# A change to a kernel

A Trainium2 kernel in raw Bass. Each change is traced through the code before it is run; then its result is given, and at the end why.

## The inputs

The reference program's inputs, by name, type and shape:

~~~text
L0_attn_x: float32 [8, 512, 128]
L0_attn_Wq: float32 [1024, 128]
L0_attn_Wk: float32 [1024, 128]
L0_attn_Wv: float32 [1024, 128]
L0_attn_Wo: float32 [128, 1024]
L0_attn_bo: float32 [128]
L0_attn_q_scale: float32 [16, 1, 64]
L0_attn_k_scale: float32 [16, 1, 64]
L0_ffn_proj_w: float32 [8, 128]
L0_ffn_proj_b: float32 [8]
L0_ffn_expert_bias: float32 [8]
L0_ffn_fc1_w: float32 [8, 256, 128]
L0_ffn_fc1_b: float32 [8, 256]
L0_ffn_fc2_w: float32 [8, 128, 256]
L0_ffn_fc2_b: float32 [8, 128]
L0_ffn_sh1_w: float32 [512, 128]
L0_ffn_sh1_b: float32 [512]
L0_ffn_sh2_w: float32 [128, 512]
L0_ffn_sh2_b: float32 [128]
L0_c: float32 [8, 128]
L0_wmod: float32 [128, 768]
~~~

## The kernel

This version passes the check below. Parts that the changes do not touch are left out, as marked.

~~~python
from contextlib import ExitStack
import concourse.bass as bass
from concourse import mybir
P = 128
ALU = mybir.AluOpType
ACT = mybir.ActivationFunctionType
AX = mybir.AxisListType
F32 = mybir.dt.float32
F32R = mybir.dt.float32r
I32 = mybir.dt.int32
U32 = mybir.dt.uint32
LN_EPS = 1e-5
# ... lines 13 to 23 left out
def rsqrt_guess(nc, out, half, x, done):
    nc.vector.tensor_scalar(half, x, -0.5, None, ALU.mult)
    nc.vector.tensor_scalar(out.bitcast(I32), x.bitcast(I32), -0.5, RSQRT_MAGIC, ALU.mult, ALU.add).then_inc(done, 1)
def rsqrt_newton(nc, pool, out, half, tmp, c15, step, done):
    for k in range(3):
        if k:
            pool.wait_ge(step, done + 4 * k)
        nc.gpsimd.tensor_tensor(tmp, out, out, ALU.mult).then_inc(step, 1)
        pool.wait_ge(step, done + 4 * k + 1)
        nc.gpsimd.tensor_tensor(tmp, tmp, half, ALU.mult).then_inc(step, 1)
        pool.wait_ge(step, done + 4 * k + 2)
        nc.gpsimd.tensor_tensor(tmp, tmp, c15, ALU.add).then_inc(step, 1)
        pool.wait_ge(step, done + 4 * k + 3)
        nc.gpsimd.tensor_tensor(out, out, tmp, ALU.mult).then_inc(step, 1)
NEWTON_OPS = 12
def adaln_attention_moe(nc, x, Wq, Wk, Wv, Wo, bo, q_scale, k_scale, proj_w, proj_b, expert_bias,
                        fc1_w, fc1_b, fc2_w, fc2_b, sh1_w, sh1_b, sh2_w, sh2_b, c, wmod, out):
    B, N, C = x.shape
    H, DH = q_scale.shape[0], q_scale.shape[2]
    E, EH = fc1_b.shape
    SH = sh1_b.shape[0]
    NT = N // P
    HP = H // 2
    TT = B * NT
    T = B * N
    CAP = -(-(-(-T * EXPERTS_PER_TOKEN // E)) * CAP_NUM // CAP_DEN)
    S_TILES = 2 * NT
    assert C == P and DH == 64 and N == 512 and HP % 4 == 0 and EH == 2 * P and SH % P == 0
    x_tok = x.rearrange("b (t p) c -> p (b t) c", p=P)
    out_tok = out.rearrange("b (t p) c -> b p t c", p=P)
    with ExitStack() as whole:
# ... lines 55 to 60 left out
            def sem(name):
                return scope.enter_context(nc.semaphore(name))
            return sb, pb, sem
        sb, pb, sem = alloc(whole)
        x1_all = sb("x1_all", [P, TT, C])
        h2_all = sb("h2_all", [P, T])
        z_all = sb("z_all", [P, TT, E])
        ident = sb("ident", [P, P])
# ... lines 69 to 73 left out
        bank = [pb(f"bank{i}") for i in range(3)]
        T2 = pb("T2", (P, 2, 512))
        bank += [T2[:, 0], T2[:, 1]] + [pb(f"bank{i}") for i in range(5, 8)]
        operands = sb("operands", [P, 16 * N], F32R)
        parts = operands[:, 0:8 * N].rearrange("p (a k n) -> p a k n", a=2, k=4)
        wqkv_h = operands[:, 8 * N:8 * N + 3 * H * DH].rearrange("p (n c) -> p n c", n=3)
        h2_h, h2_l = operands[:, 0:T], operands[:, T:2 * T]
        probsT = sb("probsT", [P, 2, 2, NT, N])
        TILES = SH // P + E * (EH // P)
        SHT = SH // P
# ... lines 84 to 87 left out
        gate_rows = free[:, 0:E * N].rearrange("p (e n) -> p e n", e=E)
        y_sum, yT = free[:, E * N:(E + 1) * N], free[:, (E + 1) * N:(E + 2) * N]
        assert 2 * T <= 16 * N and 2 * TILES * P <= 4 * NT * N and (E + 2) * N <= 4 * NT * N
# ... lines 91 to 99 left out
        PER_ROWS = 32 // E
# ... lines 101 to 129 left out
        earlier = rt_tile("earlier", (P, P))
# ... lines 131 to 139 left out
        EARLY, LATE = slice(0, TT - NT), slice(TT - NT, TT)
        steps = [0]
        def link(dve, instruction, wait=True):
# ... lines 143 to 150 left out
        def sigmoid_exp(some):
            nc.scalar.activation(t1[:, some], z_all[:, some], ACT.Exp, scale=-1.0).then_inc(s_sig, 1)
        def sigmoid_sum(dve, some, nth):
            dve.wait_ge(s_sig, nth)
            link(dve, nc.vector.tensor_scalar(t1[:, some], t1[:, some], 1.0, None, ALU.add))
        def sigmoid_inverse(dve, some):
            link(dve, nc.vector.reciprocal(t1[:, some], t1[:, some]))
        def add_bias(dve, some):
            n = some.stop - some.start
            link(dve, nc.vector.tensor_tensor(t1[:, some], t1[:, some],
                                              ebias_row[:].unsqueeze(1).to_broadcast([P, n, E]), ALU.add))
# ... lines 162 to 165 left out
        def by_highest(dve, some):
            link(dve, nc.vector.reciprocal(m1[:, some], m1[:, some]))
            link(dve, nc.vector.tensor_tensor(t1[:, some], t1[:, some], spread(m1, some), ALU.mult))
        def by_sum(dve, some):
            link(dve, nc.vector.reduce_sum(m1[:, some], t1[:, some], AX.X))
            link(dve, nc.vector.reciprocal(m1[:, some], m1[:, some]))
            link(dve, nc.vector.tensor_tensor(prob[:, some], t1[:, some], spread(m1, some), ALU.mult))
# ... lines 173 to 175 left out
        def rank_best(dve, some):
            link(dve, nc.vector.tensor_tensor(t2[:, some], t2[:, some], rev_all(some), ALU.mult))
# ... lines 178 to 181 left out
        def without_first(dve, some):
            link(dve, nc.vector.scalar_tensor_tensor(out=t1[:, some], in0=top1[:, some], scalar=-2.0, in1=prob[:, some],
                                                     op0=ALU.mult, op1=ALU.add))
# ... lines 185 to 189 left out
        def route_weights(dve, some):
            d = den[:, some]
            link(dve, nc.vector.tensor_tensor(d, m1[:, some], m2[:, some], ALU.add), wait=False)
            link(dve, nc.vector.scalar_tensor_tensor(out=t1[:, some], in0=top1[:, some], scalar=-1.0, in1=top2[:, some],
                                                     op0=ALU.add, op1=ALU.add))
            link(dve, nc.vector.tensor_scalar(d, d, CLIP, None, ALU.max), wait=False)
            link(dve, nc.vector.scalar_tensor_tensor(out=t2[:, some], in0=t1[:, some], scalar=1.0, in1=prob[:, some],
                                                     op0=ALU.add, op1=ALU.mult))
# ... lines 198 to 200 left out
            link(dve, nc.vector.tensor_tensor(by_place(weight, some), in_pairs(t2, some), share, ALU.mult))
            nc.vector.tensor_tensor(by_place(ranked, some), in_pairs(t1, some), by_place(weight, some),
                                    ALU.add).then_inc(routed, 1)
        def routing_constants(dve):
# ... lines 205 to 208 left out
            link(dve, nc.vector.tensor_tensor(earlier[:], earlier[:], same[:], ALU.mult))
            link(dve, nc.vector.tensor_scalar(span_of[:], span_of[:], E * (PER_ROWS - 1), None, ALU.bitwise_and))
            nc.vector.tensor_scalar(own_span[:], span_of[:], float(E), None, ALU.is_lt).then_inc(spans_made, 1)
        def high_h2(q):
            cols = slice(q * N, (q + 1) * N)
            nc.scalar.activation(h2_h[:, cols], h2_all[:, cols], ACT.Copy).then_inc(s_h2h, 1)
        def low_h2(pool, q):
            pool.wait_ge(s_h2h, q + 1)
            cols = slice(q * N, (q + 1) * N)
            nc.gpsimd.tensor_tensor(h2_l[:, cols], h2_all[:, cols], h2_h[:, cols].bitcast(F32),
                                    ALU.subtract).then_inc(s_h2l, 1)
        with ExitStack() as scope:
# ... lines 221 to 247 left out
            def tile_of(b, t):
                return x1_all[:, bass.ds(b * NT + t, 1)].rearrange("p o c -> p (o c)")
# ... lines 250 to 255 left out
            def aggregate(dve, count):
# ... lines 257 to 260 left out
                nc.vector.tensor_scalar(var_eps[:], mean_var[:, :, 1], LN_EPS, None, ALU.add).then_inc(ve_done, 1)
                nc.vector.tensor_scalar(neg_mean[:], mean_var[:, :, 0], -1.0, None, ALU.mult).then_inc(nm_done, 1)
# ... lines 263 to 265 left out
            def inverse_std(pool, count):
# ... lines 267 to 270 left out
                nc.gpsimd.tensor_tensor(ln_shift[:], neg_mean[:], rstd[:], ALU.mult).then_inc(shift_done, 1)
            def ln_rows(act, b, count):
                act.wait_ge(shift_done, count + 1)
                after(act, hlnT_ready, count)
                for t in range(NT):
                    last = nc.scalar.activation(h_ln[:, t], tile_of(b, t), ACT.Identity, scale=rstd[:, t:t + 1],
                                                bias=ln_shift[:, t:t + 1])
                last.then_inc(hln_done, 1)
            with ExitStack() as scope0:
# ... lines 280 to 303 left out
                with nc.Block() as block:
                    @block.sync
                    def _(sp):
                        for n, w in enumerate((Wq, Wk, Wv)):
                            sp.dma_start(raw[:, n], w.rearrange("(r p) c -> p r c", p=P)).then_inc(s_w[n], 16)
                            if n == 0:
                                sp.dma_start(x1_all[:, 0:NT], x_tok[:, 0:NT]).then_inc(x0_in, 16)
                        sp.dma_start(raw_o[:], Wo).then_inc(s_w[3], 16)
                        sp.dma_start(bo_col[:], bo.rearrange("(c o) -> c o", o=1)).then_inc(s_small, 16)
                        sp.dma_start(sh2b_col[:], sh2_b.rearrange("(c o) -> c o", o=1)).then_inc(s_small, 16)
                        for h in range(2):
                            sp.dma_start(qs_col[h * DH:(h + 1) * DH, :],
                                          q_scale.rearrange("(hp two) o d -> two d (hp o)", two=2)[h]).then_inc(s_small, 16)
                            sp.dma_start(ks_col[h * DH:(h + 1) * DH, :],
                                          k_scale.rearrange("(hp two) o d -> two d (hp o)", two=2)[h]).then_inc(s_small, 16)
                        sp.dma_start(projT[:], proj_w.rearrange("e c -> c e")).then_inc(s_small, 16)
                        sp.dma_start(projb_row[:], proj_b.partition_broadcast(P)).then_inc(s_small, 16)
                        sp.dma_start(ebias_row[:], expert_bias.partition_broadcast(P)).then_inc(s_small, 16)
                        sp.wait_ge(s_small, 9 * 16)
                        sp.dma_start(x1_all[:, NT:], x_tok[:, NT:]).then_inc(x_in, 16)
                    @block.gpsimd
                    def _(pool):
                        nc.gpsimd.memset(ident[:], 0.0).then_inc(s_ident, 1)
                        pool.wait_ge(s_ident, 1)
                        nc.gpsimd.affine_select(out=ident[:], in_=ident[:], compare_op=ALU.not_equal, fill=1.0,
# ... lines 329 to 341 left out
                    def _(pe):
                        pe.wait_ge(s_ident, 2)
                        for n in range(4):
                            pe.wait_ge(s_w[n], 16)
                            for half in range(2):
                                for r in range(4):
                                    chunk = 4 * half + r
                                    src = raw[:, n, chunk] if n < 3 else raw_o[:, chunk * P:(chunk + 1) * P]
                                    last = nc.tensor.transpose(bank[2 * n + half][:, r * P:(r + 1) * P], src, ident[:])
# ... lines 351 to 357 left out
                    def weight_part(parts, n, half):
                        w = parts[0] if n < 3 else parts[1]
                        flat = w[:, n] if n < 3 else w[:].rearrange("p h c -> p (h c)")
                        return flat[:, half * 512:(half + 1) * 512]
                    @block.scalar
                    def _(act):
# ... lines 364 to 366 left out
                        nc.scalar.activation(eT[:], cT[:], ACT.Exp, scale=-1.0).then_inc(s_exp, 1)
# ... lines 368 to 375 left out
                    def _(dve):
                        dve.wait_ge(s_exp, 1)
                        nc.vector.tensor_scalar(eT[:], eT[:], 1.0, None, ALU.add).then_inc(s_silu, 1)
# ... lines 379 to 381 left out
                        nc.vector.tensor_tensor(siluT[:], eT[:], cT[:], ALU.mult).then_inc(s_silu, 1)
# ... lines 383 to 393 left out
                        nc.vector.scalar_tensor_tensor(out=qk_scale[:], in0=qs_col[:], scalar=float(DH) ** -0.5,
                                                       in1=ks_col[:], op0=ALU.mult, op1=ALU.mult)
# ... lines 396 to 400 left out
                        for v in (CA, CB):
                            nc.vector.tensor_scalar(modT[:, v], mod_sb[:, v * B:(v + 1) * B], 1.0, None, ALU.add)
                        for k, v in enumerate((GA, GB)):
                            nc.vector.tensor_scalar(signT[:, k], mod_sb[:, v * B:(v + 1) * B], 0.0, 2.0,
                                                    ALU.is_ge, ALU.mult).then_inc(s_mc, 1)
                            nc.vector.scalar_tensor_tensor(out=clampT[:, k], in0=mod_sb[:, v * B:(v + 1) * B],
                                                           scalar=-1.0, in1=mod_sb[:, v * B:(v + 1) * B],
                                                           op0=ALU.mult, op1=ALU.max).then_inc(s_mc, 1)
# ... lines 409 to 411 left out
                        for k, v in enumerate((GA, GB)):
                            nc.vector.scalar_tensor_tensor(out=modT[:, v], in0=signT[:, k], scalar=-1.0,
                                                           in1=clampT[:, k], op0=ALU.add, op1=ALU.mult).then_inc(s_mc, 1)
                        dve.wait_ge(s_mc, 8)
                        nc.vector.tensor_scalar(modT[:, GA_BO], modT[:, GA], bo_col[:], None, ALU.mult)
                        nc.vector.tensor_scalar(modT[:, GB_B2], modT[:, GB], sh2b_col[:], None, ALU.mult)
            sb, pb, sem = alloc(scope)
            hT_h = sb("hT_h", [P, N], F32R)
            hT_l = sb("hT_l", [P, N], F32R)
# ... lines 421 to 426 left out
            probs = sb("probs", [P, 4, N])
# ... lines 428 to 431 left out
            inv_row = sb("inv_row", [P, 2, N])
            oT = sb("oT", [P, N])
            O_ROWS = HP // 2
            oT_h = sb("oT_h", [P, O_ROWS, N], F32R)
            oT_l = sb("oT_l", [P, O_ROWS, N], F32R)
            h1_out = sb("h1_out", [P, N])
            m_out = sb("m_out", [P, N])
# ... lines 439 to 511 left out
            def last_half(pair, half):
                src = T2[:, half] if pair == 2 else LAST_T[half]
                return pair_tiles(HP - 1, pair)[:, half], src.rearrange("p (k q) -> p k q", q=DH)
# ... lines 515 to 520 left out
            with nc.Block() as block:
                @block.sync
                def _(sp):
                    sp.dma_start(raw_shared[:, 0:SHT], sh1_w.rearrange("(r p) c -> p r c", p=P)).then_inc(s_shared, 16)
                    sp.dma_start(raw_shared[:, SHT:], sh2_w.rearrange("c (r h) -> c r h", h=P)).then_inc(s_shared, 16)
                    sp.wait_ge(av_step, NT * HP * B)
                    sp.dma_start(raw_up[:, SHT:], fc1_w.rearrange("e (r p) c -> p (e r) c", p=P)).then_inc(s_up, 16)
                    sp.dma_start(raw_down[:, SHT:].rearrange("p (e r) h -> p e (r h)", e=E),
                                 fc2_w.rearrange("e c h -> c e h")).then_inc(s_down, 16)
                @block.tensor
                def _(pe):
                    def project(w, hp, wb, t, front=None):
# ... lines 533 to 536 left out
                        cols = slice(hp % HP * P, (hp % HP + 1) * P)
                        toks = slice(t * P, (t + 1) * P)
                        nc.tensor.matmul(o, hT_h[:, toks], wqkv_h[:, :, cols], start=True, stop=False)
                        nc.tensor.matmul(o, hT_h[:, toks], wqkv_l[:, :, cols], start=False, stop=False)
                        nc.tensor.matmul(o, hT_l[:, toks], wqkv_h[:, :, cols], start=False,
                                         stop=True).then_inc(pj_ready, 1)
                    def transpose_q(w, hp, free):
                        pe.wait_ge(qn_done, 2 * w + 1)
                        after(pe, *free)
                        for t in range(NT):
                            last = nc.tensor.transpose(XT_BANK[:, t * P:(t + 1) * P], qkv[:, hp % 4, t, 0:P], ident[:])
                        last.then_inc(qt_ready, 1)
                    def transpose_k(w, hp):
                        pe.wait_ge(qn_done, 2 * w + 2)
                        pe.wait_ge(ql_done, w + 1)
                        for t in range(NT):
                            last = nc.tensor.transpose(XT_BANK[:, t * P:(t + 1) * P], qkv[:, hp % 4, t, P:2 * P], ident[:])
                        last.then_inc(kt_ready, 1)
                    def scores(u, hp, pair):
# ... lines 556 to 559 left out
                        toks = slice(pair * P, (pair + 1) * P)
                        own = parts[:, hp % 2]
                        for q, k in ((QH, KH), (QH, KL), (QL, KH)):
                            for head in range(2):
                                rows = slice(head * DH, (head + 1) * DH)
                                last = nc.tensor.matmul(s_bank(hp, 2 * pair + head)[:], own[rows, q, toks], own[rows, k],
# ... lines 566 to 568 left out
                    def transpose_probs(u, pair):
# ... lines 570 to 577 left out
                        for head in range(2):
                            for j in range(NT):
                                for half in range(2):
                                    rows = slice(half * DH, (half + 1) * DH)
                                    at = (NT * head + j) * DH
                                    last = nc.tensor.transpose(out[half][:, at:at + DH],
                                                               probs[rows, (2 * pair + head) % 4, j * P:(j + 1) * P],
                                                               ident[rows, rows])
                        last.then_inc(t_ready, 1)
                    def inverse_rows(u, *free):
# ... lines 588 to 590 left out
                        for t in range(NT):
                            last = nc.tensor.transpose(XT_BANK[:, t * P:(t + 1) * P],
                                                       inv_wide[:, t].rearrange("p h d -> p (h d)"), ident[:])
                        last.then_inc(r_ready, 1)
                    def weigh_values(u, hp, j):
# ... lines 596 to 599 left out
                        for head in range(2):
                            rows = slice(head * DH, (head + 1) * DH)
                            cols = slice(2 * P + head * DH, 2 * P + (head + 1) * DH)
                            last = nc.tensor.matmul(O_BANK[rows, :], qkv[:, hp % 4, j, cols],
# ... lines 604 to 618 left out
                    def transpose_y(b, *free, adds=3):
# ... lines 620 to 622 left out
                        for t in range(NT):
                            last = nc.tensor.transpose(M_BANK[:, t * P:(t + 1) * P], m_out[:, t * P:(t + 1) * P], ident[:])
                        last.then_inc(yT_ready, 1)
                    def transpose_ln(nth, *free):
# ... lines 627 to 629 left out
                        for t in range(NT):
                            last = nc.tensor.transpose(M_BANK[:, t * P:(t + 1) * P], h_ln[:, t], ident[:])
# ... lines 632 to 640 left out
                    def transpose_shared(j, free):
                        pe.wait_ge(s_shared, 32)
                        after(pe, *free)
                        for r in range(SHT):
                            last = nc.tensor.transpose(M_BANK[:, r * P:(r + 1) * P], raw_shared[:, SHT * j + r], ident[:])
# ... lines 646 to 728 left out
                def _(act):
# ... lines 730 to 736 left out
                    def high_q(w, hp):
                        act.wait_ge(qt_ready, w + 1)
                        after(act, s_ready, S_TILES * (w - 1))
                        nc.scalar.activation(parts[:, hp % 2, QH], XT_BANK[:], ACT.Copy,
                                             scale=qk_scale[:, hp % HP:hp % HP + 1]).then_inc(qh_done, 1)
# ... lines 742 to 744 left out
                    def exponentials(u, hp, i):
# ... lines 746 to 749 left out
                        nc.scalar.activation(probs[:, i % 4], s_bank(hp, i)[:], ACT.Exp, bias=neg_max[:, i:i + 1],
# ... lines 751 to 758 left out
                    def modulate1(b):
# ... lines 760 to 762 left out
                        nc.scalar.activation(h1_out[:], M_BANK[:], ACT.Identity, scale=mod1[:, 0:1],
                                             bias=mod1[:, 1:2]).then_inc(h1_done, 1)
                    def gate_y(b):
# ... lines 766 to 768 left out
                        nc.scalar.activation(m_out[:], M_BANK[:], ACT.Identity, scale=mod2[:, 0:1],
                                             bias=mod2[:, 1:2]).then_inc(y_first, 1)
                    def modulate2(b):
                        act.wait_ge(hlnT_ready, h2_nth(b) + 1)
                        nc.scalar.activation(m_out[:], M_BANK[:], ACT.Identity, scale=mod2[:, 2:3],
                                             bias=mod2[:, 3:4]).then_inc(h2_done, 1)
                    def keep_h2(b):
                        act.wait_ge(h2_done, b + 1)
                        nc.scalar.activation(h2_all[:, bass.ts(b, N)], m_out[:], ACT.Copy).then_inc(h2_kept, 1)
# ... lines 778 to 848 left out
                def _(dve):
# ... lines 850 to 859 left out
                    def low_q(w, hp):
                        dve.wait_ge(qh_done, w + 1)
                        nc.vector.scalar_tensor_tensor(out=parts[:, hp % 2, QL], in0=XT_BANK[:],
                                                       scalar=qk_scale[:, hp % HP:hp % HP + 1],
                                                       in1=parts[:, hp % 2, QH].bitcast(F32), op0=ALU.mult,
# ... lines 865 to 881 left out
                    def normalise(u, hp):
# ... lines 883 to 885 left out
                        nc.vector.tensor_tensor(oT[:], O_BANK[:], inv_row[:, hp % 2], ALU.mult).then_inc(o_done, 1)
                    def take_mod(dst, cols, b, done, free):
                        after(dve, *free)
                        for k, v in enumerate(cols):
                            last = nc.vector.tensor_copy(dst[:, k:k + 1], modT[:, v, bass.ts(b, 1)])
                        last.then_inc(done, 1)
                    def split_h1(b, t):
                        dve.wait_ge(h1_done, b + 1)
                        after(dve, pj_ready, NT * (HP * b - 1) + t + 1)
                        toks = slice(t * P, (t + 1) * P)
                        nc.vector.tensor_copy(hT_h[:, toks], h1_out[:, toks]).then_inc(h1h_done, 1)
                        dve.wait_ge(h1h_done, NT * b + t + 1)
                        nc.vector.tensor_tensor(hT_l[:, toks], h1_out[:, toks], hT_h[:, toks].bitcast(F32),
                                                ALU.subtract).then_inc(hT_ready, 1)
                    def add_y(b, k, adds=None):
# ... lines 901 to 905 left out
                        nc.vector.scalar_tensor_tensor(out=m_out[:], in0=M_BANK[:], scalar=mod2[:, 0:1], in1=m_out[:],
                                                       op0=ALU.mult, op1=ALU.add).then_inc(y_more, 1)
                    def residual(b):
                        dve.wait_ge(yT_ready, b + 1)
                        rows = x1_all[:, bass.ts(b, NT)]
                        nc.vector.tensor_tensor(rows, M_BANK[:].rearrange("p (t c) -> p t c", t=NT), rows,
                                                ALU.add).then_inc(x1_done, 1)
                    def logits(b):
                        dve.wait_ge(z_ready, b + 1)
                        rows = z_all[:, bass.ts(b, NT)]
                        nc.vector.tensor_tensor(rows, M_BANK[:, 0:NT * E].rearrange("p (t e) -> p t e", t=NT),
                                                projb_row[:].unsqueeze(1).to_broadcast([P, NT, E]), ALU.add).then_inc(z_done, 1)
# ... lines 918 to 936 left out
                    def norm_first(b, hp, pair):
                        rows = norm_of(b, hp)
                        if rows and pair == 1:
                            stats_there(dve, rows[1])
                        if not is_const(b, LAST) and (hp, pair) in ((5, 1), (5, 2), (5, 3), (6, 0)):
                            split_h1(b + 1, (pair - 1) % NT)
                    def norm_last(b, hp, pair):
                        rows = norm_of(b, hp)
                        if rows and pair == 0:
                            tile_stats(rows[0])
                            if hp == H1T_HP - 1:
                                take_mod(mod1, (CA, SA), b + 1, mod1_done, (h1_done, b + 1))
                        if rows and pair == 1:
                            aggregate(dve, rows[1])
                            guess_std(dve, rows[1])
                    def slot(b, hp):
# ... lines 953 to 955 left out
                        for pair in range(NT):
# ... lines 957 to 981 left out
                            if is_const(b, LAST) and hp == HP - 2:
                                if pair == 0:
                                    sigmoid_sum(dve, EARLY, 1)
                                sigmoid_inverse(dve, slice((TT - NT) // NT * pair, (TT - NT) // NT * (pair + 1)))
# ... lines 986 to 1034 left out
                    for _ in range(3):
                        link(dve, nc.vector.tensor_tensor(rstd_t[:], rstd[:], rstd[:], ALU.mult))
                        link(dve, nc.vector.tensor_tensor(rstd_t[:], rstd_t[:], var_half[:], ALU.mult))
                        link(dve, nc.vector.scalar_tensor_tensor(out=rstd[:], in0=rstd_t[:], scalar=1.5, in1=rstd[:],
                                                                 op0=ALU.add, op1=ALU.mult))
                    link(dve, nc.vector.tensor_tensor(ln_shift[:], neg_mean[:], rstd[:], ALU.mult))
                    after(dve, hlnT_ready, nth)
                    for t in range(NT):
                        last = nc.vector.tensor_scalar(h_ln[:, t], tile_of(LAST, t), rstd[:, t:t + 1], ln_shift[:, t:t + 1],
                                                       ALU.mult, ALU.add)
# ... lines 1045 to 1049 left out
                def _(pool):
                    def square_projection(w, hp, t):
# ... lines 1052 to 1055 left out
                        nc.gpsimd.tensor_tensor(sq[:, t], qk, qk, ALU.mult).then_inc(sq_done, 1)
                    def normalise_qk(w, hp):
# ... lines 1058 to 1060 left out
                        scale = rn[:].rearrange("p (t n) -> p t n", n=4)
                        for part in range(2):
                            rows = qkv[:, hp % 4, :, part * P:(part + 1) * P].rearrange("p t (n d) -> p t n d", d=DH)
                            by = scale[:, :, 2 * part:2 * part + 2].unsqueeze(3).to_broadcast([P, NT, 2, DH])
                            nc.gpsimd.tensor_tensor(rows, rows, by, ALU.mult).then_inc(qn_done, 1)
                    def widen(u, hp):
# ... lines 1067 to 1069 left out
                        nc.gpsimd.tensor_tensor(inv_wide[:], src.unsqueeze(3).to_broadcast([P, NT, 2, DH]),
                                                c1.unsqueeze(2).unsqueeze(3).to_broadcast([P, NT, 2, DH]),
                                                ALU.mult).then_inc(wide_done, 1)
                    def split_o(b, hp):
# ... lines 1074 to 1077 left out
                        nc.gpsimd.tensor_tensor(oT_h[:, row], oT[:], c1.to_broadcast([P, N]), ALU.mult).then_inc(oh_done, 1)
# ... lines 1079 to 1117 left out
        with ExitStack() as scope:
# ... lines 1119 to 1127 left out
            act_out = sb("act_out", [P, 4, N])
            hid_h = sb("hid_h", [P, 4, N], F32R)
            hid_l = sb("hid_l", [P, 4, N], F32R)
# ... lines 1131 to 1134 left out
            with ExitStack() as scope2:
# ... lines 1136 to 1190 left out
                def shared_sync(sp):
                    sp.dma_start(up_bias[:, 0:SHT], sh1_b.rearrange("(r p) -> p r", p=P)).then_inc(s_bias, 16)
                    sp.dma_start(up_bias[:, SHT:], fc1_b.rearrange("e (r p) -> p (e r)", p=P)).then_inc(s_bias, 16)
                    for t in range(SPANS):
                        sp.dma_start(b2_all[t * E:(t + 1) * E, :], fc2_b).then_inc(s_bias2, 16)
                    sp.wait_ge(s_bias, 32)
                    sp.wait_ge(s_bias2, 16 * SPANS)
                def shared_gpsimd(pool):
# ... lines 1199 to 1210 left out
                    for j in range(PER_ROWS):
                        last = nc.gpsimd.tensor_tensor(b2_span[:, j], b2_all[:], own_span[:, j:j + 1].to_broadcast([P, C]),
                                                       ALU.mult)
                    last.then_inc(b2_made, 1)
                def shared_tensor(pe):
                    def transpose_weights(j):
# ... lines 1217 to 1221 left out
                        for r in range(4):
                            last = nc.tensor.transpose(GROUP_BANK[:, r * P:(r + 1) * P], raw[:, r], ident[:])
# ... lines 1224 to 1228 left out
                    def turn(out, tile):
                        for h in range(SPAN):
                            last = nc.tensor.transpose(out[:, h * P:(h + 1) * P], tile[:, h], ident[:])
                        last.then_inc(turned, 1)
                    def up(c, k):
# ... lines 1234 to 1236 left out
                        cols = bass.ts(c, N)
                        nc.tensor.matmul(H2_BANK[k % 2][:], sh_up_h[:, k], h2_h[:, cols], start=True, stop=False)
                        nc.tensor.matmul(H2_BANK[k % 2][:], sh_up_l[:, k], h2_h[:, cols], start=False, stop=False)
                        nc.tensor.matmul(H2_BANK[k % 2][:], sh_up_h[:, k], h2_l[:, cols], start=False,
# ... lines 1241 to 1279 left out
                def shared_scalar(act):
# ... lines 1281 to 1283 left out
                    def keep(c):
                        act.wait_ge(down2_done, SHT * (c + 1))
                        nc.scalar.activation(shared[:, bass.ts(c, N)], Y2_BANKS[c % 2][:], ACT.Copy).then_inc(shared_kept, 1)
                    def chunk(c):
                        for k in range(SHT):
# ... lines 1289 to 1293 left out
                            nc.scalar.activation(act_out[:, k], H2_BANK[k % 2][:], ACT.Gelu,
                                                 bias=up_bias[:, k:k + 1]).then_inc(gelu2_done, 1)
# ... lines 1296 to 1305 left out
                def shared_vector(dve):
# ... lines 1307 to 1332 left out
                    def compare(m):
                        for j in range(3):
                            last = nc.vector.tensor_scalar((passed, equal, run)[j][:], rankedT[:],
                                                           cand_u[:, j:j + 1].bitcast(F32), None,
                                                           ALU.is_ge, ALU.add, accum_out=part_count[:, j:j + 1])
                        last.then_inc(count_in, 1)
                    def search(m):
                        dve.wait_ge(count_out, m + 1)
                        nc.vector.tensor_scalar(enough[:], COUNT_BANK[:, 0:3], float(CAP), None, ALU.is_ge, ALU.add,
                                                accum_out=digits).then_inc(thr, 1)
                        dve.wait_ge(thr, 6 * m + 1)
                        nc.vector.tensor_scalar(inc_u[:], digits, float(2 ** (TOP - 2 * m)), None,
                                                ALU.mult).then_inc(thr, 1)
# ... lines 1346 to 1365 left out
                    link(dve, nc.vector.tensor_scalar(passed[:], rankedT[:], limit, None, ALU.is_gt, ALU.add,
                                                 accum_out=in_part[:, 0:1]), wait=False)
                    nc.vector.tensor_scalar(equal[:], rankedT[:], limit, None, ALU.is_equal, ALU.add,
                                            accum_out=in_part[:, 1:2]).then_inc(fin_in, 1)
                    dve.wait_ge(fin_in, 1)
                    nc.vector.tensor_tensor_scan(run[:], ones[:], equal[:], 0.0, ALU.mult, ALU.add)
                    low_group(GROUPS - 1)
                    dve.wait_ge(fin_out, 1)
                    link(dve, nc.vector.tensor_scalar(room[:], fin[:, 0:1], -1.0, float(CAP), ALU.mult, ALU.add))
                    link(dve, nc.vector.tensor_tensor(room[:], room[:], fin[:, 3:4], ALU.subtract))
                    link(dve, nc.vector.scalar_tensor_tensor(out=run[:], in0=run[:], scalar=room[:], in1=equal[:],
                                                        op0=ALU.is_le, op1=ALU.mult))
                    link(dve, nc.vector.tensor_tensor(run[:], run[:], passed[:], ALU.add))
                    nc.vector.tensor_tensor(gatesT[:], run[:], probT_ps, ALU.mult).then_inc(gT2_copied, 1)
            sb, pb, sem = alloc(scope)
            ET = TILES - SHT
            LAG = 4
            weighed = sb("weighed", [P, 2, N])
            mod3 = sb("mod3", [P, 2])
            H_BANK, Y_BANKS, Z_BANK = bank[0:4], [y[:] for y in bank[4:6]], bank[6]
            BIAS_BANKS = [y[:] for y in bank[6:8]]
            BIAS_SETS = B // len(BIAS_BANKS)
            assert SPANS == 2 * B and PER_ROWS == 4 and BIAS_SETS == LAG == 4
            def bias_batch(part, g):
                return 4 * (part % 2) + 2 * g + part // 2
            gT2_out = sem("gT2_out")
            bias_ready = sem("bias_ready")
            bias_added = sem("bias_added")
            rows_in = [sem(f"rows_in{e}") for e in range(E)]
            sum_done = sem("sum_done")
            up_ready = sem("up_ready")
            gelu_done = sem("gelu_done")
            mul_done = sem("mul_done")
            hi_done = sem("hi_done")
            lo_even = sem("lo_even")
            lo_odd = sem("lo_odd")
            down_done = sem("down_done")
            mod3_done = sem("mod3_done")
            yc_done = sem("yc_done")
# ... lines 1405 to 1410 stand in the diff
                    batch(b)
            def none_before(b):
                return isinstance(b, int) and b == 0
            def keep_last(act):
                act.wait_ge(down2_done, SHT * B)
                nc.scalar.activation(shared[:, bass.ts(B - 1, N)], Y2_BANKS[(B - 1) % 2][:], ACT.Copy).then_inc(shared_kept, 1)
            def experts_sync(sp):
                def store(b):
                    sp.wait_ge(out_done, b + 1)
                    sp.dma_start(out_tok[bass.ds(b, 1)].rearrange("o p t c -> p (o t) c"),
                                 x1_all[:, bass.ts(b, NT)]).then_inc(stored, 16)
                def load_gates(b, e):
                    after(sp, mul_done, E * (b - 1) + e + 1)
                    sp.dma_start(gate_rows[:, e].rearrange("p (t k) -> p t k", t=NT // SPAN),
                                 scratch_rows[e, bass.ts(b, NT // SPAN)].partition_broadcast(P)).then_inc(rows_in[e], 16)
                def batch(b, store_too=True):
                    for e in range(E):
                        if e == E // 2 and store_too:
                            store(b - 2)
                        load_gates(b, e)
                sp.wait_ge(gT2_copied, 1)
                sp.dma_start(gate_scratch, gatesT[:]).then_inc(gT2_out, 16)
                sp.wait_ge(gT2_out, 16)
                load_gates(0, 0)
                for e in range(1, E):
                    load_gates(0, e)
                batch(1, False)
# ... lines 1438 to 1445 stand in the diff
                    if none_before(b) and k < 4:
                        pe.wait_ge(*((gelu2_done, SHT * B), (gelu2_done, SHT * B), (shared_kept, B - 1),
                                     (g_low, GROUPS))[k])
                    cols = bass.ts(b, N)
                    o, w = H_BANK[k % 4][:], k
                    nc.tensor.matmul(o, up_h[:, w], h2_h[:, cols], start=True, stop=False)
                    nc.tensor.matmul(o, up_l[:, w], h2_h[:, cols], start=False, stop=False)
                    nc.tensor.matmul(o, up_h[:, w], h2_l[:, cols], start=False, stop=True).then_inc(up_ready, 1)
                def down(b, k):
                    if k % 2 == 0:
                        after(pe, mul_done, E * b + k // 2 - 1)
                    if none_before(b) and k == 2:
                        pe.wait_ge(shared_kept, B)
                    pe.wait_ge((lo_even, lo_odd)[k % 2], ET // 2 * b + k // 2 + 1)
                    w, out = k, Y_BANKS[k // 2 % 2]
                    nc.tensor.matmul(out, down_h[:, w], hid_h[:, k % 4], start=(k % 2 == 0), stop=False)
                    nc.tensor.matmul(out, down_l[:, w], hid_h[:, k % 4], start=False, stop=False)
                    nc.tensor.matmul(out, down_h[:, w], hid_l[:, k % 4], start=False,
                                     stop=(k % 2 == 1)).then_inc(down_done, 1)
                def expert_biases(part):
                    if part == 0:
                        pe.wait_ge(gT2_copied, 1)
                        pe.wait_ge(b2_made, 1)
                    after(pe, bias_added, len(BIAS_BANKS) * part)
                    for half in range(2):
                        for g in range(len(BIAS_BANKS)):
                            span = 2 * bias_batch(part, g) + half
                            rows = slice(32 * (span // PER_ROWS), 32 * (span // PER_ROWS + 1))
                            last = nc.tensor.matmul(BIAS_BANKS[g][:, half * ROUTE:(half + 1) * ROUTE],
                                                    b2_span[rows, span % PER_ROWS], gatesT[rows, :],
                                                    start=True, stop=True)
                    last.then_inc(bias_ready, 1)
                def back_to_tokens(b):
                    pe.wait_ge(yc_done, b + 1)
                    after(pe, out_done, b)
                    for t in range(NT):
                        last = nc.tensor.transpose(Z_BANK[:, t * P:(t + 1) * P], yT[:, t * P:(t + 1) * P], ident[:])
                    last.then_inc(z3_ready, 1)
                def batch(b):
                    for k in range(ET):
                        up(b, k)
                        if none_before(b) and 1 <= k <= BIAS_SETS:
                            expert_biases(k - 1)
                        if k >= LAG:
                            down(b, k - LAG)
                        elif not none_before(b):
                            down(b - 1, ET + k - LAG)
                        if k == 8 and not none_before(b):
                            back_to_tokens(b - 1)
# ... lines 1495 to 1501 stand in the diff
                    act.wait_ge(gelu_done, n + 1)
                    if none_before(b) and k < 4:
                        act.wait_ge(down2_done, SHT * (B - 1) + k + 1)
                    after(act, down_done, n - 3)
                    nc.scalar.activation(hid_h[:, k % 4], act_out[:, k % 4], ACT.Copy).then_inc(hi_done, 1)
                def take_sum(b):
                    act.wait_ge(sum_done, E * (b + 1))
                    act.wait_ge(mod3_done, b + 1)
                    after(act, z3_ready, b)
                    nc.scalar.activation(yT[:], y_sum[:], ACT.Identity, scale=mod3[:, 0:1],
                                         bias=mod3[:, 1:2]).then_inc(yc_done, 1)
                def batch(b):
                    for k in range(ET):
                        n = ET * b + k
                        act.wait_ge(up_ready, n + 1)
                        if none_before(b) and k < 4:
                            act.wait_ge(lo2_done, SHT * (B - 1) + k + 1)
                        after(act, (lo_even, lo_odd)[k % 2], ET // 2 * b + k // 2 - 1)
                        nc.scalar.activation(act_out[:, k % 4], H_BANK[k % 4][:], ACT.Gelu,
                                             bias=up_bias[:, SHT + k:SHT + k + 1]).then_inc(gelu_done, 1)
                        if k == 0 and none_before(b):
                            keep_last(act)
                        if k >= 1:
                            high(b, k - 1)
                        elif not none_before(b):
                            high(b - 1, ET - 1)
                        if k == 6 and not none_before(b):
# ... lines 1529 to 1535 stand in the diff
                    nc.vector.tensor_tensor(hid_l[:, k % 4], act_out[:, k % 4], hid_h[:, k % 4].bitcast(F32),
                                            ALU.subtract).then_inc(lo_odd, 1)
                def add_biases(part):
                    dve.wait_ge(bias_ready, part + 1)
                    dve.wait_ge(shared_kept, B)
                    for g in range(len(BIAS_BANKS)):
                        cols = slice(bias_batch(part, g) * N, (bias_batch(part, g) + 1) * N)
                        nc.vector.tensor_tensor(shared[:, cols], BIAS_BANKS[g], shared[:, cols],
                                                ALU.add).then_inc(bias_added, 1)
                def weigh(b, e):
                    dve.wait_ge(rows_in[e], 16 * (b + 1))
                    dve.wait_ge(down_done, ET * b + 2 * e + 2)
                    after(dve, sum_done, E * b + e - 1)
                    nc.vector.tensor_tensor(weighed[:, e % 2], Y_BANKS[e % 2], gate_rows[:, e],
                                            ALU.mult).then_inc(mul_done, 1)
                def add_up(b, e):
                    if e == 0:
                        after(dve, yc_done, b)
                    dve.wait_ge(mul_done, E * b + e + 1)
                    after(dve, sum_done, E * b + e)
                    base = y_sum if e else shared[:, bass.ts(b, N)]
                    nc.vector.tensor_tensor(y_sum, weighed[:, e % 2], base, ALU.add).then_inc(sum_done, 1)
                def take_mod3(b):
                    after(dve, yc_done, b)
                    for j, v in enumerate((GB, GB_B2)):
                        last = nc.vector.tensor_copy(mod3[:, j:j + 1], modT[:, v, bass.ts(b, 1)])
                    last.then_inc(mod3_done, 1)
                def add_residual(b):
                    dve.wait_ge(z3_ready, b + 1)
                    rows = x1_all[:, bass.ts(b, NT)]
                    nc.vector.tensor_tensor(rows, Z_BANK[:].rearrange("p (t c) -> p t c", t=NT), rows,
                                            ALU.add).then_inc(out_done, 1)
                def batch(b):
                    for k in range(ET):
                        owner_of = (b, (k - LAG) // 2) if k >= LAG else (b - 1, (ET + k - LAG) // 2)
                        due = k % 2 == 1 and (k >= LAG or not none_before(b))
                        if due:
                            weigh(*owner_of)
                        if k % 2 == 1:
                            low(b, k)
                        if none_before(b) and k < BIAS_SETS:
                            add_biases(k)
                        if due:
                            add_up(*owner_of)
                        if k == LAG and not none_before(b):
                            take_mod3(b - 1)
# ... lines 1582 to 1592 stand in the diff
                        pool.wait_ge(hi_done, ET * b + k + 1)
                        nc.gpsimd.tensor_tensor(hid_l[:, k % 4], act_out[:, k % 4], hid_h[:, k % 4].bitcast(F32),
                                                ALU.subtract).then_inc(lo_even, 1)
                over_all(pool, batch)
            with nc.Block() as block:
                @block.sync
                def _(sp):
                    shared_sync(sp)
                    experts_sync(sp)
                @block.tensor
                def _(pe):
                    shared_tensor(pe)
                    experts_tensor(pe)
                @block.scalar
                def _(act):
                    shared_scalar(act)
                    experts_scalar(act)
                @block.vector
                def _(dve):
                    shared_vector(dve)
                    experts_vector(dve)
                @block.gpsimd
                def _(pool):
                    shared_gpsimd(pool)
                    experts_gpsimd(pool)
_INS = ["L0_attn_x", "L0_attn_Wq", "L0_attn_Wk", "L0_attn_Wv", "L0_attn_Wo", "L0_attn_bo", "L0_attn_q_scale",
        "L0_attn_k_scale", "L0_ffn_proj_w", "L0_ffn_proj_b", "L0_ffn_expert_bias", "L0_ffn_fc1_w", "L0_ffn_fc1_b",
        "L0_ffn_fc2_w", "L0_ffn_fc2_b", "L0_ffn_sh1_w", "L0_ffn_sh1_b", "L0_ffn_sh2_w", "L0_ffn_sh2_b", "L0_c",
        "L0_wmod"]
def kernel(**inputs):
    import numpy as np
    import concourse.bacc as bacc
# ... lines 1625 to 1636 left out
~~~

## The check

Each version is built for the chip and then run in the instruction-level simulator with its race detector on. The run must end, and the outputs must be finite and agree with the reference within bounds. A version can fail by a data race, a semaphore race, a deadlock, NaN or inf, wrong values, a read of memory that it has not written, or a refusal by the build. The simulator fills memory that was never written with NaN and refuses most reads of bytes that still belong to an earlier tile.

## Change 1, to the kernel above

~~~diff
--- before.py
+++ after.py
@@ -1405,6 +1405,18 @@
             z3_ready = sem("z3_ready")
             out_done = sem("out_done")
             stored = sem("stored")
+            half_weighed = sem("half_weighed")
+            half_summed = sem("half_summed")
+            half_scaled = sem("half_scaled")
+            half_turned = sem("half_turned")
+            half_out = sem("half_out")
+            HALVES = 2
+            HT = NT // HALVES
+            HALF_N = N // HALVES
+            def half_cols(half):
+                return slice(half * HALF_N, (half + 1) * HALF_N)
+            def half_tiles(half):
+                return slice((B - 1) * NT + half * HT, (B - 1) * NT + (half + 1) * HT)
             def over_all(engine, batch):
                 batch(0)
                 with engine.Fori(1, B) as b:
@@ -1438,8 +1450,11 @@
                 with sp.Fori(2, B) as b:
                     batch(b)
                 store(B - 2)
-                store(B - 1)
-                sp.wait_ge(stored, 16 * B)
+                for half in range(HALVES):
+                    sp.wait_ge(half_out, half + 1)
+                    sp.dma_start(out_tok[B - 1, :, half * HT:(half + 1) * HT],
+                                 x1_all[:, half_tiles(half)]).then_inc(stored, 16)
+                sp.wait_ge(stored, 16 * (B - 1 + HALVES))
             def experts_tensor(pe):
                 def up(b, k):
                     after(pe, gelu_done, ET * b + k - 3)
@@ -1495,7 +1510,13 @@
                 over_all(pe, batch)
                 for k in range(ET - LAG, ET):
                     down(B - 1, k)
-                back_to_tokens(B - 1)
+                pe.wait_ge(gelu_done, ET * B)
+                for half in range(HALVES):
+                    pe.wait_ge(half_scaled, half + 1)
+                    for t in range(HT):
+                        toks = slice((half * HT + t) * P, (half * HT + t + 1) * P)
+                        last = nc.tensor.transpose(H_BANK[half][:, t * P:(t + 1) * P], yT[:, toks], ident[:])
+                    last.then_inc(half_turned, 1)
             def experts_scalar(act):
                 def high(b, k):
                     n = ET * b + k
@@ -1529,7 +1550,12 @@
                             take_sum(b - 1)
                 over_all(act, batch)
                 high(B - 1, ET - 1)
-                take_sum(B - 1)
+                act.wait_ge(mod3_done, B)
+                act.wait_ge(z3_ready, B - 1)
+                for half in range(HALVES):
+                    act.wait_ge(half_summed, half + 1)
+                    nc.scalar.activation(yT[:, half_cols(half)], y_sum[:, half_cols(half)], ACT.Identity,
+                                         scale=mod3[:, 0:1], bias=mod3[:, 1:2]).then_inc(half_scaled, 1)
             def experts_vector(dve):
                 def low(b, k):
                     dve.wait_ge(hi_done, ET * b + k + 1)
@@ -1582,11 +1608,26 @@
                         if k == 10 and not none_before(b):
                             add_residual(b - 1)
                 over_all(dve, batch)
-                for e in range(E - LAG // 2, E):
+                take_mod3(B - 1)
+                for e in range(E - LAG // 2, E - 1):
                     weigh(B - 1, e)
                     add_up(B - 1, e)
-                take_mod3(B - 1)
-                add_residual(B - 1)
+                e = E - 1
+                dve.wait_ge(rows_in[e], 16 * B)
+                dve.wait_ge(down_done, ET * B)
+                dve.wait_ge(sum_done, E * (B - 1) + e)
+                for half in range(HALVES):
+                    cols = half_cols(half)
+                    nc.vector.tensor_tensor(weighed[:, e % 2, cols], Y_BANKS[e % 2][:, cols], gate_rows[:, e, cols],
+                                            ALU.mult).then_inc(half_weighed, 1)
+                    dve.wait_ge(half_weighed, half + 1)
+                    nc.vector.tensor_tensor(y_sum[:, cols], weighed[:, e % 2, cols], y_sum[:, cols],
+                                            ALU.add).then_inc(half_summed, 1)
+                for half in range(HALVES):
+                    dve.wait_ge(half_turned, half + 1)
+                    rows = x1_all[:, half_tiles(half)]
+                    nc.vector.tensor_tensor(rows, H_BANK[half][:, 0:HALF_N].rearrange("p (t c) -> p t c", t=HT), rows,
+                                            ALU.add).then_inc(half_out, 1)
             def experts_gpsimd(pool):
                 def batch(b):
                     for k in range(0, ET, 2):
~~~

### Trace

1. The diff, hunk by hunk.
 - Hunk 1: five semaphores (`half_weighed`, `half_summed`, `half_scaled`, `half_turned`, `half_out`), constants `HALVES`, `HT`, `HALF_N`, and two slice helpers.
 - Hunk 2 (sync): `store(B - 1)` becomes two DMAs gated by `half_out`; the final `stored` target changes.
 - Hunk 3 (PE): `back_to_tokens(B - 1)` becomes a wait on `gelu_done` and two half turns into `H_BANK[0]` and `H_BANK[1]`.
 - Hunk 4 (ACT): `take_sum(B - 1)` becomes two half activations from `y_sum` to `yT`.
 - Hunk 5 (DVE): `take_mod3(B - 1)` moves ahead; the last expert's weigh, add and residual are done in halves.

2. Constants. `PER_ROWS = 32 // E` with `PER_ROWS == 4` gives E = 8. `EH == 2 * P` gives ET = 16. `BIAS_SETS = B // 2 == 4` gives B = 8. N = 512 gives NT = 4, so HT = 2 and HALF_N = 256. `half_cols` gives 0:256 and 256:512. `half_tiles` gives 28:30 and 30:32, the last four of TT = 32.

3. Sync. Does each wait still have enough increments? `add_residual(b - 1)` runs in batches 1 to 7, so `out_done` ends at 7. `store(B - 2)` waits for 7, which is met; the removed eighth increment had only `store(B - 1)` as its printed waiter. `stored` receives 7 whole stores and 2 halves: 9 × 16 = 144, and `16 * (B - 1 + HALVES)` is 144. That wait takes the full total, so mixed partial completions from several DMAs cannot meet it early. `out_tok[B - 1, :, half * HT:(half + 1) * HT]` is [128, 2, 128], and `x1_all[:, half_tiles(half)]` has the same shape. The DRAM ranges of the two halves are different token tiles. Each DMA waits for the DVE increment attached to the add that wrote its rows.

4. DVE, the moved `take_mod3(B - 1)`. Could it overwrite `mod3` while ACT still reads it for batch 6? It opens with `after(dve, yc_done, b)`, b = 7. `take_sum(b - 1)` in batches 1 to 7 gives `yc_done` = 7 once `take_sum(6)` has finished. ACT issues that one at k == 6 of batch 7; what it needs is `sum_done` 56, `mod3_done` 7 and `z3_ready` 6. DVE produced the first two before reaching the tail: batch 6's last `add_up` (owner e = 7) at k = 3 of batch 7, and `take_mod3(6)` at k = 4. No cycle there. `mod3_done` then becomes 8.

5. DVE, e = 6. The loop `range(E - LAG // 2, E - 1)` is only 6. The last in-batch owner is k = 15, (15 − 4) // 2 = 5, so nothing is skipped. `weigh(7, 6)` waits `rows_in[6]` 128, `down_done` 112 + 14 = 126, `sum_done` 61. `mul_done` goes to 63 and `sum_done` to 63.

6. DVE, e = 7. `rows_in[7]` ≥ 128 is the eighth load of that row. `down_done` ≥ 128 is all 16 × 8 downs. `sum_done` ≥ 63 is e = 6's add. Slot `weighed[:, 1]` was last read by `add_up(7, 5)`, the 62nd increment, covered by 63. The `y_sum` read after a write is covered by 63 as well. The Trainium skill warns that VectorE's drain does not make a same-engine read-after-write safe; here each add is held by `dve.wait_ge(half_weighed, half + 1)`, with the increment on the multiply. The half-1 multiply writes columns 256:512, away from what the half-0 add reads. Operands: one PSUM input (bank 5, via `Y_BANKS[1]`) and one SBUF input for the multiply, two SBUF inputs at partition 0 for the add. All legal.

7. Now `mul_done` stops at 63 and `sum_done` at 63. Does anyone need 64? `down(7, 14)` waits 8 × 7 + 7 − 1 = 62. The last gate load waits 8 × 6 + 8 = 56. `take_sum` was the only printed reader of `sum_done` at `E * (b + 1)`, and its last remaining call, b = 6, asks 56. No stranded waiter.

8. ACT. After `high(B - 1, ET - 1)`, it waits `mod3_done` 8, given in step 4 independently of anything ACT has yet to do except `yc_done` 7, already issued. `z3_ready` 7 comes from `back_to_tokens(6)` at k == 8 of PE's batch 7, so those transposes have finished reading `yT` before it is overwritten. `half_summed` 1 then 2 covers each `y_sum` half. The DVE add of half 1 writes 256:512 while ACT reads 0:256: disjoint. `yc_done` ends at 7; waits above 7 came only from `back_to_tokens(7)`, which is gone.

9. PE. Are `H_BANK[0]` and `H_BANK[1]` free? Their last users are `up(7, 12)` and `up(7, 13)`, read by Gelu k = 12 and 13. `pe.wait_ge(gelu_done, ET * B)` asks 128, the total that ACT reaches at k = 15 of batch 7, before `high(7, 15)`. The wait therefore covers every Gelu read and cannot hang. The downs before it go to banks 4 and 5. Then `half_scaled` orders each `yT` half. The two transposes of a half fill columns 0:128 and 128:256 of its bank; nothing accumulates, and the Trainium skill's PSUM page allows several transposes packed into one bank on that ground. The increment rides on the second transpose, and TensorE matmuls complete in program order.

10. Bank conflict among engines? While PE writes bank 1, DVE may read bank 0; these are separate banks. DVE reads of bank 5 happen after `down_done` 128, with no later PE write there. ACT in the tail touches only SBUF. `add_residual(6)` reads `Z_BANK` (bank 6) at k == 10, which no tail instruction writes.

11. Final DVE loop. `half_turned` 1, 2 guard the reads. `H_BANK[half][:, 0:HALF_N]` rearranged with t = HT is [128, 2, 128], matching `rows`. Token mapping: transpose t of half h takes columns (2h + t) × 128 of `yT` and lands on tile 28 + 2h + t, the same mapping that four transposes had before. DVE finishes both half sums before waiting on `half_turned`, so the DVE → ACT → PE → DVE chain has no cycle.

12. Remaining places. Nested functions in `experts_vector` take `e` as a parameter and bind their own `cols` and `rows`, so the new locals leak into nothing. No SBUF or PSUM is added. Five semaphores are added; the scope's full count stands in left-out lines. The helper `after` is not shown, but the new lines use plain `wait_ge`.

13. Weighing. No printed line leaves an access unordered or a count short. The riskiest new access is the reuse of `H_BANK[0]` and `H_BANK[1]` for the turned halves, closed by `pe.wait_ge(gelu_done, ET * B)`; next is the early `mod3` write, closed by `after(dve, yc_done, b)`. The forecast is that the version passes, the residual risk lying in left-out lines such as the semaphore total.

Verdict before the run: it passes the check (chance of passing: 92 in 100).

### Result

The version passed the check. It also gave the right result on a Trainium2 chip.

## Why change 1 passed

A near version failed with a data race:

~~~text
PsumBankConflict: PSUM bank conflict (core 0): PE WRITE(bank6) and the earlier DVE READ(bank6) both use PSUM bank 6, partitions 0-31, and nothing orders them: the earlier instruction is DVE instruction #1988 and engine PE is only synchronized with DVE instructions through #1987.
Prior Instruction I-22078 : DVE TensorTensor wait:S[half_turned]>=1 out=[dt.float32@x1_all_set+3584:[[4096, 128], [1, 256]]] in=[dt.float32@bank6_set:[[512, 128], [1, 256]], dt.float32@x1_all_set+3584:[[4096, 128], [1, 256]]] op=AluOpType.add  update:S[half_out]++1
[cut]
~~~

From that version to this one:

~~~diff
--- before.py
+++ after.py
@@ -1511,9 +1511,10 @@
                 for k in range(ET - LAG, ET):
                     down(B - 1, k)
-                pe.wait_ge(out_done, B - 1)
+                pe.wait_ge(gelu_done, ET * B)
                 for half in range(HALVES):
                     pe.wait_ge(half_scaled, half + 1)
-                    for t in range(half * HT, (half + 1) * HT):
-                        last = nc.tensor.transpose(Z_BANK[:, t * P:(t + 1) * P], yT[:, t * P:(t + 1) * P], ident[:])
+                    for t in range(HT):
+                        toks = slice((half * HT + t) * P, (half * HT + t + 1) * P)
+                        last = nc.tensor.transpose(H_BANK[half][:, t * P:(t + 1) * P], yT[:, toks], ident[:])
                     last.then_inc(half_turned, 1)
             def experts_scalar(act):
@@ -1626,5 +1627,5 @@
                     dve.wait_ge(half_turned, half + 1)
                     rows = x1_all[:, half_tiles(half)]
-                    nc.vector.tensor_tensor(rows, Z_BANK[:, half_cols(half)].rearrange("p (t c) -> p t c", t=HT), rows,
+                    nc.vector.tensor_tensor(rows, H_BANK[half][:, 0:HALF_N].rearrange("p (t c) -> p t c", t=HT), rows,
                                             ALU.add).then_inc(half_out, 1)
             def experts_gpsimd(pool):
~~~

The tail overlaps PE turning the second half with DVE reading the first. That could most easily break on PSUM.

The near version turned both halves into `Z_BANK`, at different columns. Its second turn waited only for `half_scaled`, which DVE's sums feed through ACT, and not for the residual add that `half_turned` releases. The message names that add as the earlier access: wait `half_turned` >= 1, reading 256 columns of bank6, with nothing ordering PE's write after it. The `PE WRITE` is likely a second-half transpose. Disjoint columns do not help: the message counts bank and partitions, and the Trainium skill's PSUM page says a different address in the same bank and quadrant still collides.

`nc.tensor.transpose(H_BANK[half][:, t * P:(t + 1) * P], yT[:, toks], ident[:])` gives each half its own bank, 0 and 1. The matching DVE line reads `H_BANK[half][:, 0:HALF_N]`, so PE writes bank 1 while DVE reads bank 0.

The new banks had other users, the up projections read by Gelu. `pe.wait_ge(gelu_done, ET * B)` waits for all 128 Gelus, so those reads have ended. The old `out_done` wait guarded `Z_BANK` and is no longer needed there.

The trace in hindsight. The forecast was right. Steps 9 and 10 decided it. Step 9 closes the bank reuse with the count of 128, and step 10 states that "while PE writes bank 1, DVE may read bank 0", the separation whose absence the near version's message reports.

The recounts agree: 144 for `stored`, 62 and 56 against `mul_done` 63, and 56 for the last `take_sum`. The message's `x1_all_set+3584` is 28 × 128, which matches tile 28, and its row of 4096 matches 32 tiles.

Step 12 rested on left-out lines for the semaphore total, and step 4 on the helper `after`, which is not printed; the passing build settles the total. The run that passed with the race detector on settles the doubt over the early `mod3` write; a right result on the chip alone would not show that the write is ordered.

To carry over. When a tail is split into halves so that TensorE writes one while VectorE reads the other, check that the halves use different PSUM banks (or at least different quadrants) or that a wait orders the read before the next write; disjoint columns of one bank and quadrant are not enough. For borrowed banks, check that the wait covers their last earlier reader.
